# A change to a kernel

A Trainium2 kernel in raw Bass. Each change is traced through the code before it is run; then its result is given, and at the end why.

## The inputs

From the reference program:

~~~python
kernel_name = 'mk_prb_d1_jaxref_r4_e2b38f'
~~~

The reference program's inputs, by name, type and shape:

~~~text
L0_attn_hidden_states: float32 [2, 4096, 512]
L0_attn_Wq: float32 [512, 512]
L0_attn_Wk: float32 [512, 512]
L0_attn_Wv: float32 [512, 512]
L0_attn_Wb: float32 [512, 16]
L0_attn_o_norm_weight: float32 [32]
L0_attn_Wo: float32 [512, 512]
L0_ffn_gate_w: float32 [512, 1536]
L0_ffn_up_w: float32 [512, 1536]
L0_ffn_down_w: float32 [1536, 512]
L0_ffn_gate_scale: float32 [1536]
L0_ffn_up_scale: float32 [1536]
L0_ffn_down_scale: float32 [512]
~~~

## The kernel

This version passes the check below. Parts that the changes do not touch are left out, as marked.

~~~python
import concourse.bass as bass
from concourse import mybir
from contextlib import ExitStack
BATCH, LENGTH, DM = 2, 4096, 512
HEADS, DH = 16, 32
INNER = 1536
P = 128
SPAN_B = 256
SPANS = LENGTH // SPAN_B
TOK = BATCH * SPAN_B
TILES = TOK // P
CHUNK = 32
STEPS = SPAN_B // CHUNK
BC = BATCH * STEPS
QUADS = P // DH
MS = HEADS // QUADS
KT_ = DM // P
IC = INNER // P
LN_EPS = O_EPS = 1e-05
JOB_K, JOB_V, JOB_B, JOB_Q, JOB_WO, JOB_DN = 0, 4, 8, 9, 21, 41
PROJECTIONS = 13
XT_BANKS = [1, 2, 3, 1]
DENSE, XT_FIRST = 49, 4
DONE_XT = 44
TILED = 32
DONE_UW, DONE_CHAIN = 8, 16
V_STEPS, P_STEPS = 98, 61
FUSE_RING = 4
SPLIT = 11
LOW_FIRST = 3
OUT_AT = {7: 0, 9: 1, 11: 2, 14: 3}
FUSE_AT = {3: 3, 18: 4, 22: 5, 26: 6, 30: 7}
NEWTONS = 3
def gate_up_job(half):
    return 13 + half if half < 8 else 17 + half
def done_dense(job):
    return job if job < JOB_DN + 3 else DENSE - 1
def delta_block_kernel(nc: bass.Bass, x: bass.AP, wq: bass.AP, wk: bass.AP, wv: bass.AP, wb: bass.AP,
                       onw: bass.AP, wo: bass.AP, gate_w: bass.AP, up_w: bass.AP, down_w: bass.AP,
                       gate_s: bass.AP, up_s: bass.AP, down_s: bass.AP, out: bass.AP):
    F32, F16, BF16, I32 = mybir.dt.float32, mybir.dt.float16, mybir.dt.bfloat16, mybir.dt.int32
    ALU = mybir.AluOpType
    ACT = mybir.ActivationFunctionType
    AX = mybir.AxisListType.X
    x_v = x.rearrange("b (i h p) d -> b i p h d", h=2, p=P)
    out_v = out.rearrange("b (i h p) d -> b i p h d", h=2, p=P)
    ctx = ExitStack()
    with ctx:
        def sb(name, shape, dt=F32):
            return ctx.enter_context(nc.sbuf_tensor(name, shape, dt))
        def sem(name):
            return ctx.enter_context(nc.semaphore(name))
        w_hi = sb("w_hi", [P, KT_, 3 * DM + P], F16)
        w_lo = sb("w_lo", [P, KT_, 3 * DM + P], F16)
        wo_hi = sb("wo_hi", [P, MS, DM], F16)
        wo_lo = sb("wo_lo", [P, MS, DM], F16)
        wgu = sb("wgu", [P, KT_, 2 * INNER], F16)
        wd = sb("wd", [P, IC, DM], BF16)
        xs = sb("xs", [P, 2, TILES, DM])
        xt_hi = sb("xt_hi", [P, KT_, TOK], F16)
        xt_lo = sb("xt_lo", [P, KT_, TOK], F16)
        f_hi = sb("f_hi", [P, IC, TOK], F16)
        f_lo = sb("f_lo", [P, IC, TOK], F16)
        sg = sb("sg", [P, 2, TOK])
        fuse = sb("fuse", [P, FUSE_RING, TOK])
        kpv = sb("kpv", [P, 3, MS * BC * DH])
        qt = sb("qt", [P, MS * BC, DH])
        kq = sb("kq", [P, MS * BC, 2, CHUNK])
        at = sb("at", [P, 2048])
        mt = sb("mt", [P, 2048])
        outer_v = sb("outer_v", [P, 512])
        outer_p = sb("outer_p", [P, 256])
        state = sb("state", [P, BATCH, MS, DH])
        bt = sb("bt", [P, BC, CHUNK])
        tb = sb("tb", [P, MS, BC])
        beta = sb("beta", [P, MS * BC])
# ... lines 77 to 83 left out
        ident = sb("ident", [P, P])
        causal = sb("causal", [P, CHUNK])
        ones = sb("ones", [P, 1])
        neg_half = sb("neg_half", [P, MS * BC])
# ... lines 88 to 104 left out
        D = [ctx.enter_context(nc.psum_tensor(f"D{b}", [P, 512], F32)) for b in range(4)]
        T = [ctx.enter_context(nc.psum_tensor(f"T{b}", [P, 512], F32)) for b in range(4)]
        kt, pt, vt = (kpv[:, i, :].rearrange("p (n d) -> p n d", d=DH) for i in range(3))
        t_flat = qt[:, :, :].rearrange("p n d -> p (n d)")
        a_nat = at[:, :].rearrange("p (g n s) -> p g n s", g=2, n=32)
        t_prob = t_flat.rearrange("p (g i c) -> p g i c", g=2, i=CHUNK)
        m_prob = mt[:, :].rearrange("p (g j i) -> p g j i", g=2, j=CHUNK)
        tt = mt[:, :].rearrange("p (n t) -> p n t", t=CHUNK)
        xn = at[:, :].rearrange("p (j d) -> p j d", j=TILES)
        o_hi, o_lo = f_hi[:, IC - MS:, :], f_lo[:, IC - MS:, :]
        kq_flat = kq[:, :, :, :].rearrange("p n a t -> p (n a t)")
        o_t = kq_flat[:, 0:2048].rearrange("p (m n) -> p m n", m=MS)
        o_tok = kq_flat[:, 2048:4096]
# ... lines 118 to 123 left out
        dense_done, tiled_done = sem("dense_done"), sem("tiled_done")
# ... lines 125 to 141 left out
        m_ready, zero_ready, diag_ready, t_ready = sem("m_ready"), sem("zero_ready"), sem("diag_ready"), sem("t_ready")
        tt_ready, p_ready = sem("tt_ready"), sem("p_ready")
        u_ready, w_ready, r_ready, s_ready = sem("u_ready"), sem("w_ready"), sem("r_ready"), sem("s_ready")
        ws_read, qs_ready, otok_ready = sem("ws_read"), sem("qs_ready"), sem("otok_ready")
        sg_ready, f_ready, fhi_ready, flo_ready = sem("sg_ready"), sem("f_ready"), sem("fhi_ready"), sem("flo_ready")
        dn_ready, acc_ready, wo_added = sem("dn_ready"), sem("acc_ready"), sem("wo_added")
# ... lines 148 to 150 left out
        def at_span(it, par, per_span, n=0):
            return it * (2 * per_span) + (par * per_span + n)
        block = ctx.enter_context(nc.Block())
        @block.sync
        def _(sp):
# ... lines 156 to 163 left out
            for h in range(QUADS):
                sp.dma_start(onw4[32 * h:32 * h + 32, :], onw.rearrange("(d o) -> d o", o=1), allow_slow_non_contiguous=True).then_inc(small_loaded, 16)
            sp.dma_start(gs[:, :], gate_s.rearrange("(c p) -> p c", p=P), allow_slow_non_contiguous=True).then_inc(small_loaded, 16)
            sp.dma_start(us[:, :], up_s.rearrange("(c p) -> p c", p=P), allow_slow_non_contiguous=True).then_inc(small_loaded, 16)
            sp.dma_start(ds_row[:, :], down_s.partition_broadcast(P)).then_inc(small_loaded, 16)
            for n in range(12):
# ... lines 170 to 181 left out
            def load_x(span, par):
                for b in range(BATCH):
                    sp.dma_start(xs[:, par, 2 * b:2 * b + 2, :], x_v[b, span]).then_inc(x_loaded, 16)
            def store_y(span, par):
                for b in range(BATCH):
                    sp.dma_start(out_v[b, span], xs[:, par, 2 * b:2 * b + 2, :]).then_inc(y_stored, 16)
# ... lines 188 to 206 left out
        def _(pe):
            def quads(out, lhs, rhs, start=True, stop=True):
                for h in range(QUADS):
                    s = slice(32 * h, 32 * h + 32)
                    last = nc.tensor.matmul(out[s], lhs[s], rhs[s], start=start, stop=stop)
                return last
            def transpose_xn(j, bank):
                for k in range(KT_):
                    last = nc.tensor.transpose(D[bank][:, k * P:(k + 1) * P], xn[:, j, k * P:(k + 1) * P], ident[:, :])
                last.then_inc(dense_done, 1)
            def project_out(j, bank):
                n = 0
                for m in range(MS):
                    for o_part, w in ((o_hi, wo_hi), (o_lo, wo_hi), (o_hi, wo_lo)):
                        last = nc.tensor.matmul(D[bank][:, :], o_part[:, m, j * P:(j + 1) * P], w[:, m, :],
                                                start=n == 0, stop=n == 3 * MS - 1)
                        n += 1
                last.then_inc(dense_done, 1)
# ... lines 225 to 237 left out
            def two_spans(it):
                for par in range(2):
                    def since(per_span, n=0):
                        return at_span(it, par, per_span, n)
                    def take(job):
                        before = job - 4
                        if before < 0:
                            pe.wait_ge(*((dn_ready, since(TILES)) if job == 0 else (xt_lo_ready, since(TILES, TILES))))
                        elif before < JOB_V:
                            pe.wait_ge(k_raw, since(MS, before + 1))
# ... lines 248 to 255 left out
                        else:
                            half = before - (PROJECTIONS if before < JOB_WO else PROJECTIONS + TILES)
                            pe.wait_ge(f_ready if half % 2 else sg_ready, since(IC, half // 2 + 1))
                        return job % 4
                    pe.wait_ge(xt_lo_ready, since(TILES, TILES))
# ... lines 261 to 271 left out
                    def gate_up(half):
                        bank = take(gate_up_job(half))
                        ic, side = divmod(half, 2)
                        c = side * INNER + ic * P
                        for k in range(KT_):
                            nc.tensor.matmul(D[bank][:, :], wgu[:, k, c:c + P], xt_hi[:, k, :], start=k == 0, stop=False)
                            last = nc.tensor.matmul(D[bank][:, :], wgu[:, k, c:c + P], xt_lo[:, k, :],
                                                    start=False, stop=k == KT_ - 1)
                        last.then_inc(dense_done, 1)
                    def gram(g):
                        pe.wait_ge(kq_ready, since(MS, g // 2 + 1))
                        if g < 4:
                            pe.wait_ge(qs_ready if g < 2 else o_ready, since(STEPS))
                        else:
                            pe.wait_ge(p_ready, since(8, g - 3))
                        pe.nop(nofuse=True)
                        for n in range(8):
                            both = kq_flat.rearrange("p (n t) -> p n t", t=2 * CHUNK)[:, 8 * g + n, :]
                            last = quads(T[g % 4][:, 64 * n:64 * n + 64], both[:, 0:CHUNK], both)
                        last.then_inc(tiled_done, 1)
                    for g in range(8):
                        gram(g)
# ... lines 294 to 300 left out
                    for g in range(8):
                        pe.wait_ge(tt_ready, since(2, g // 4 + 1))
                        pe.wait_ge(*((u_ready, since(8, g - 3)) if g >= 4 else (p_ready, since(8, g + 5))))
                        pe.nop(nofuse=True)
                        for n in range(8):
                            pc = 8 * g + n
                            last = quads(T[g % 4][:, 64 * n:64 * n + 64], tt[:, pc, :], kpv[:, 0:3:2, pc * DH:(pc + 1) * DH])
                        last.then_inc(tiled_done, 1)
                        gate_up(16 + g)
                    def down(j, part):
                        bank = (JOB_DN + j) % 4
                        if j == 0:
                            pe.wait_ge(flo_ready, since(IC, 3 * part + 3))
                        for ic in range(3 * part, 3 * part + 3):
                            nc.tensor.matmul(D[bank][:, :], f_hi[:, ic, j * P:(j + 1) * P], wd[:, ic, :], start=ic == 0, stop=False)
                            last = nc.tensor.matmul(D[bank][:, :], f_lo[:, ic, j * P:(j + 1) * P], wd[:, ic, :],
                                                    start=False, stop=ic == IC - 1)
                        if part == 3:
                            last.then_inc(dense_done, 1)
                    for c in range(STEPS):
                        if c == 0:
                            pe.wait_ge(w_ready, since(8, 8))
                        pe.wait_ge(s_ready, since(STEPS, c))
                        pe.wait_ge(*((qs_ready, since(STEPS, c - 1)) if c >= 2 else (u_ready, since(8, 8))))
                        pe.nop(nofuse=True)
                        for b in range(BATCH):
                            for m in range(MS):
                                n, pc = b * MS + m, m * BC + b * STEPS + c
                                last = quads(T[c % 2][:, 64 * n:64 * n + 64], state[:, b, m, :],
                                             kq_flat[:, 64 * pc:64 * pc + 64])
                        last.then_inc(tiled_done, 1)
                        if c % 2 == 0:
                            take(JOB_DN + c // 2)
# ... lines 334 to 338 left out
                        for b in range(BATCH):
                            for m in range(MS):
                                n, pc = b * MS + m, m * BC + b * STEPS + c
                                last = quads(T[2 + c % 2][:, 64 * n:64 * n + 64], vt[:, pc, :],
                                             kpv[:, 0:2, pc * DH:(pc + 1) * DH])
                        last.then_inc(tiled_done, 1)
                        down(c // 2, 2 * (c % 2) + 1)
                        if c == STEPS - 2:
                            for j in range(TILES):
                                pe.wait_ge(xn_ready, since(TILES, TILES + j + 1))
                                pe.wait_ge(*((dn_ready, since(TILES, j + 1)) if j < 3 else (xt_lo_ready, since(TILES, TILES + 1))))
                                transpose_xn(j, XT_BANKS[j])
            two_spans(0)
# ... lines 352 to 359 left out
        def _(act):
            def evacuate_xt(j, bank):
                nc.scalar.activation(xt_hi[:, :, j * P:(j + 1) * P], D[bank][:, :].rearrange("p (k n) -> p k n", k=KT_),
                                     ACT.Copy).then_inc(xt_hi_ready, 1)
# ... lines 364 to 382 left out
            def o_squares(it, par):
                act.wait_ge(otok_ready, at_span(it, par, 1, 1))
                nc.scalar.activation(flat(pt), o_tok, ACT.Square, scale=q_scale[:, :]).then_inc(o_sq, 1)
            def o_high(it, par):
                act.wait_ge(ot_ready, at_span(it, par, 1, 1))
                nc.scalar.activation(o_hi, o_t, ACT.Copy).then_inc(ohi_ready, 1)
            def two_spans(it):
                for par in range(2):
                    def since(per_span, n=0):
                        return at_span(it, par, per_span, n)
                    def full(job):
                        act.wait_ge(dense_done, since(DENSE, XT_FIRST + done_dense(job) + 1))
                        return job % 4
# ... lines 396 to 408 left out
                    def high_part(ic):
                        act.wait_ge(f_ready, since(IC, ic + 1))
                        nc.scalar.activation(f_hi[:, ic, :], fuse[:, ic % FUSE_RING, :], ACT.Copy).then_inc(fhi_ready, 1)
                    def silu_gate(ic):
                        bank = full(gate_up_job(2 * ic))
                        nc.scalar.activation(sg[:, ic % 2, :], D[bank][:, :], ACT.Silu,
                                             scale=gs[:, ic:ic + 1]).then_inc(sg_ready, 1)
                        if ic % 8:
                            high_part(ic - 1)
                    def copy_u(g):
                        act.wait_ge(w_ready, since(8, g + 1))
                        nc.scalar.activation(vt[:, 8 * g:8 * g + 8, :],
                                             T[g % 4][:, :].rearrange("p (n a d) -> p n a d", n=8, a=2)[:, :, 1, :],
                                             ACT.Copy).then_inc(u_ready, 1)
# ... lines 423 to 442 left out
            o_high(SPANS // 2, 0)
        @block.gpsimd
        def _(pool):
            nc.gpsimd.memset(ident[:, :], 0.0).then_inc(consts, 1)
            pool.wait_ge(consts, 1)
            nc.gpsimd.affine_select(out=ident[:, :], in_=ident[:, :], compare_op=ALU.not_equal, fill=1.0, base=0,
                                    pattern=[[-1, P]], channel_multiplier=1).then_inc(consts, 1)
            nc.gpsimd.memset(neg_half[:, :], -0.5)
            nc.gpsimd.memset(pos_half[:, :], 0.5)
            nc.gpsimd.memset(ones[:, :], 1.0)
            nc.gpsimd.memset(sq_acc, 0.0)
            nc.gpsimd.memset(causal[:, :], 1.0).then_inc(consts, 1)
            pool.wait_ge(consts, 3)
            for h in range(QUADS):
                c = causal[32 * h:32 * h + 32, :]
                nc.gpsimd.affine_select(out=c, in_=c, compare_op=ALU.is_ge, fill=0.0, base=0,
                                        pattern=[[1, CHUNK]], channel_multiplier=-1).then_inc(consts, 1)
                pool.wait_ge(consts, 4 + h)
            pool.wait_ge(var_ready, 1)
            nc.gpsimd.tensor_tensor(rstd[:, :], var_e[:, :], neg_half[:, 0:TILES], ALU.pow).then_inc(rstd_ready, 1)
            pool.wait_ge(amax_ready, 5)
            nc.gpsimd.partition_all_reduce(amax_all[:, :], amax[:, :], P, bass.bass_isa.ReduceOp.absmax).then_inc(amax_summed, 1)
            for n in range(8):
                acc = sq_acc[:, (n % 2) * INNER:(n % 2 + 1) * INNER]
                pool.wait_ge(sq_ready, n + 1)
                if n:
                    pool.wait_ge(sq_added, n)
                nc.gpsimd.tensor_tensor(acc, acc, vt_flat[:, 0:INNER], ALU.add).then_inc(sq_added, 1)
            pool.wait_ge(bound2_ready, 1)
            nc.gpsimd.tensor_tensor(b_b[:, :], b_a[:, :], pos_half[:, :], ALU.pow).then_inc(bound_ready, 1)
            pool.wait_ge(ffn_ready, 1)
            def inverse_root(x, y, step, after_last):
                for n in range(NEWTONS):
                    if n:
                        after_last()
                    step(nc.gpsimd.tensor_tensor(newton[:, :], y, y, ALU.mult))
                    after_last()
                    step(nc.gpsimd.tensor_tensor(newton[:, :], newton[:, :], x, ALU.mult))
                    after_last()
                    step(nc.gpsimd.tensor_scalar(newton[:, :], newton[:, :], -0.5, 1.5, ALU.mult, ALU.add))
                    after_last()
                    last = nc.gpsimd.tensor_tensor(y, y, newton[:, :], ALU.mult)
                    if n < NEWTONS - 1:
                        step(last)
                return last
            def o_norm(it, par, step, after_last):
                pool.wait_ge(sso_ready, at_span(it, par, 1, 1))
                inverse_root(sso[:, :], ro[:, :], step, after_last).then_inc(ro_ready, 1)
            def o_low(it, par):
                pool.wait_ge(ohi_ready, at_span(it, par, 1, 1))
                nc.gpsimd.tensor_tensor(o_lo, o_t, o_hi, ALU.subtract).then_inc(olo_ready, 1)
            def two_spans(it):
                for par in range(2):
                    def since(per_span, n=0):
                        return at_span(it, par, per_span, n)
                    steps = [0]
                    def step(ins):
                        ins.then_inc(p_step, 1)
                        steps[0] += 1
                    def after_last():
                        pool.wait_ge(p_step, since(P_STEPS, steps[0]))
                        pool.nop(nofuse=True)
                    o_norm(it, par, step, after_last)
                    pool.wait_ge(ssk_ready, since(1, 1))
                    inverse_root(ssk[:, :], rk[:, :], step, after_last).then_inc(rk_ready, 1)
                    o_low(it, par)
                    def low_part(ic):
                        pool.wait_ge(fhi_ready, since(IC, ic + 1))
                        pool.nop(nofuse=True)
                        nc.gpsimd.tensor_tensor(f_lo[:, ic, :], fuse[:, ic % FUSE_RING, :], f_hi[:, ic, :],
                                                ALU.subtract).then_inc(flo_ready, 1)
                    pool.wait_ge(q_sq, since(MS, MS))
                    pool.wait_ge(kq_ready, since(MS, MS))
                    pool.nop(nofuse=True)
                    nc.gpsimd.memset(t_flat, 0.0).then_inc(zero_ready, 1)
                    for ic in range(LOW_FIRST):
                        low_part(ic)
                    pool.wait_ge(diag_ready, since(1, 1))
                    pool.wait_ge(m_ready, since(2, 2))
                    pool.nop(nofuse=True)
                    for j in range(SPLIT, CHUNK - 1):
                        rows, cols = CHUNK - 1 - j, j + 1 - SPLIT
                        shape = [P, 2, rows, cols]
                        tmp = outer_p[:, 0:2 * rows * cols].rearrange("p (g i c) -> p g i c", g=2, c=cols)
                        if j > SPLIT:
                            after_last()
                        step(nc.gpsimd.tensor_tensor(tmp, m_prob[:, :, j, j + 1:].unsqueeze(3).to_broadcast(shape),
                                                     t_prob[:, :, j, SPLIT:j + 1].unsqueeze(2).to_broadcast(shape), ALU.mult))
                        after_last()
                        rest = t_prob[:, :, j + 1:, SPLIT:j + 1]
                        ins = nc.gpsimd.tensor_tensor(rest, rest, tmp, ALU.subtract)
                        if j < CHUNK - 2:
                            step(ins)
                        else:
                            ins.then_inc(t_ready, 1)
                    for ic in range(LOW_FIRST, IC):
                        low_part(ic)
                    assert steps[0] == P_STEPS, steps
                    def add_down(j):
                        pool.wait_ge(dn_ready, since(TILES, j + 1))
                        pool.nop(nofuse=True)
                        nc.gpsimd.tensor_tensor(xs[:, par, j, :], xs[:, par, j, :], fuse[:, j % 2, :], ALU.add).then_inc(acc_ready, 1)
                    pool.wait_ge(var_ready, since(1, 2))
                    nc.gpsimd.tensor_tensor(rstd[:, :], var_e[:, :], neg_half[:, 0:TILES], ALU.pow).then_inc(rstd_ready, 1)
                    for j in range(TILES):
                        add_down(j)
            two_spans(0)
            with pool.Fori(1, SPANS // 2) as it:
                two_spans(it)
            count = [0]
            def last_step(ins):
                ins.then_inc(p_step, 1)
                count[0] += 1
            def after_last():
                pool.wait_ge(p_step, P_STEPS * SPANS + count[0])
            o_norm(SPANS // 2, 0, last_step, after_last)
            o_low(SPANS // 2, 0)
        @block.vector
        def _(dve):
            def layer_norm_stats(j, par):
                return nc.vector.bn_stats(stats[:, j, :], xs[:, par, j, :])
            def layer_norm_apply(j, par):
                return nc.vector.tensor_scalar(xn[:, j, :], xs[:, par, j, :], mv[:, j, 0:1], rstd[:, j:j + 1],
                                               ALU.subtract, ALU.mult)
            def low_xt(j, bank):
                nc.vector.tensor_tensor(xt_lo[:, :, j * P:(j + 1) * P], D[bank][:, :].rearrange("p (k n) -> p k n", k=KT_),
                                        xt_hi[:, :, j * P:(j + 1) * P], ALU.subtract).then_inc(xt_lo_ready, 1)
            done = [0]
            def one(ins):
                ins.then_inc(set_v, 1)
                done[0] += 1
                dve.wait_ge(set_v, done[0])
            dve.wait_ge(x_loaded, 32)
            for j in range(TILES):
# ... lines 577 to 583 left out
            for j in range(TILES):
                dve.wait_ge(xt_hi_ready, j + 1)
                low_xt(j, XT_BANKS[j])
            flat = lambda t: t[:, :, :].rearrange("p n d -> p (n d)")
            one(nc.vector.memset(w_hi[:, :, 3 * DM:], 0.0))
            one(nc.vector.memset(w_lo[:, :, 3 * DM:], 0.0))
# ... lines 590 to 592 left out
            for n, src in enumerate((flat(qt), flat(kt), flat(vt), wb_raw[:, :, :].rearrange("p k c -> p (k c)"), flat(pt))):
                dve.wait_ge(w_loaded[n], 16)
                nc.vector.tensor_reduce(amax[:, n:n + 1], src, AX, ALU.max, apply_absolute_value=True).then_inc(amax_ready, 1)
            dve.wait_ge(amax_summed, 1)
            one(nc.vector.tensor_scalar(amax_all[:, :], amax_all[:, :], 2.0 ** -100, None, ALU.max))
            one(nc.vector.tensor_scalar(amax_e[:, :].bitcast(I32), amax_all[:, :].bitcast(I32), 0x7F800000, None, ALU.bitwise_and))
            one(nc.vector.tensor_scalar(w_scale[:, :].bitcast(I32), amax_e[:, :].bitcast(I32), -1.0, float((254 + 13) << 23),
                                        ALU.mult, ALU.add))
            one(nc.vector.tensor_scalar(w_inv[:, :].bitcast(I32), amax_e[:, :].bitcast(I32), float(13 << 23), None, ALU.subtract))
            one(nc.vector.tensor_scalar(q_scale[:, :], w_inv[:, 0:1], float(DH) ** -0.5, None, ALU.mult))
            nc.vector.tensor_scalar(w_inv[:, 3:4], w_inv[:, 3:4], 0.5, None, ALU.mult).then_inc(scales_ready, 1)
            wb_out = lambda w: w[:, :, 3 * DM:].rearrange("p k (h q) -> p k h q", q=32)[:, :, :, 0:MS]
            wb_in = wb_raw[:, :, :].rearrange("p k (m h) -> p k h m", h=QUADS)
            for k in range(KT_):
                one(nc.vector.tensor_scalar(wb_out(w_hi)[:, k], wb_in[:, k], w_scale[:, 3:4], None, ALU.mult))
            for k in range(KT_):
                ins = nc.vector.scalar_tensor_tensor(wb_out(w_lo)[:, k], wb_in[:, k], w_scale[:, 3:4], wb_out(w_hi)[:, k],
                                                     ALU.mult, ALU.subtract)
            ins.then_inc(proj_ready, 1)
            for n, src in enumerate((qt, kt, vt)):
                dve.wait_ge(hi_ready, n + 1)
                nc.vector.scalar_tensor_tensor(w_lo[:, :, n * DM:(n + 1) * DM],
                                               flat(src).rearrange("p (k c) -> p k c", k=KT_), w_scale[:, n:n + 1],
                                               w_hi[:, :, n * DM:(n + 1) * DM], ALU.mult, ALU.subtract).then_inc(proj_ready, 1)
            dve.wait_ge(hi_ready, 4)
            nc.vector.scalar_tensor_tensor(wo_lo[:, :, :], flat(pt).rearrange("p (k c) -> p k c", k=KT_), w_scale[:, 4:5],
                                           wo_hi[:, :, :], ALU.mult, ALU.subtract).then_inc(proj_ready, 1)
            dve.wait_ge(proj_ready, 5)
            def round_piece(n):
                w, c = raw[n % 2], magic[n % 2]
                dve.wait_ge(stage_loaded[n % 2], 16 * (n // 2 + 1))
                one(nc.vector.tensor_scalar(c.bitcast(I32), w.bitcast(I32), 0x7F800000, None, ALU.bitwise_and))
                one(nc.vector.tensor_scalar(c, c, 2.0 ** -6, 1.5 * 2.0 ** 20, ALU.max, ALU.mult))
                one(nc.vector.tensor_tensor(w, w, c, ALU.add))
                return w, c
            for n in range(8):
                w, c = round_piece(n)
                nc.vector.tensor_tensor(wgu[:, n // 2, (n % 2) * INNER:(n % 2 + 1) * INNER], w, c, ALU.subtract).then_inc(wgu_ready, 1)
                dve.wait_ge(wgu_ready, n + 1)
            dve.wait_ge(norms_full, 1)
# ... lines 633 to 643 left out
            for n in range(8, 12):
                w, c = round_piece(n)
                one(nc.vector.tensor_tensor(w, w, c, ALU.subtract))
                for i in range(3):
                    ic = 3 * (n - 8) + i
                    ins = nc.vector.tensor_scalar(wd[:, ic, :], w[:, i * DM:(i + 1) * DM], row_inv[:, ic:ic + 1], None, ALU.mult)
                ins.then_inc(wd_ready, 1)
                dve.wait_ge(wd_ready, n - 7)
            one(nc.vector.memset(state[:, :, :, :], 0.0))
# ... lines 653 to 658 left out
            def o_by_token(it, par):
                dve.wait_ge(o_ready, at_span(it, par, STEPS))
                nc.vector.transpose(o_tok, flat(qt)).then_inc(otok_ready, 1)
            def root_guess(x, y):
                return nc.vector.tensor_scalar(y.bitcast(I32), x.bitcast(I32), -0.5, float(0x5F3759DF), ALU.mult, ALU.add)
            def o_sums(it, par, after, step):
                dve.wait_ge(o_sq, at_span(it, par, 1, 1))
                after(step(nc.vector.tensor_reduce(sso[:, :], pt[:, :, :], AX, ALU.add)))
                after(step(nc.vector.scalar_tensor_tensor(sso[:, :], sso[:, :], 1.0 / DH, ssq[:, :], ALU.mult, ALU.add)))
                root_guess(sso[:, :], ro[:, :]).then_inc(sso_ready, 1)
            def o_scale(it, par, step):
                dve.wait_ge(ro_ready, at_span(it, par, 1, 1))
                o3 = o_tok.rearrange("p (n d) -> p n d", d=DH)
                return step(nc.vector.scalar_tensor_tensor(o3, o3, q_scale[:, :], per_token(ro), ALU.mult, ALU.mult))
            def two_spans(it):
                for par in range(2):
                    def since(per_span, n=0):
                        return at_span(it, par, per_span, n)
                    steps = [0]
                    def step(ins):
                        ins.then_inc(v_step, 1)
                        steps[0] += 1
                        return steps[0]
                    def after(n):
                        dve.wait_ge(v_step, since(V_STEPS, n))
                    def full(job):
                        dve.wait_ge(dense_done, since(DENSE, XT_FIRST + done_dense(job) + 1))
                        return job % 4
                    def group(t, m):
                        return flat(t)[:, m * TOK:(m + 1) * TOK]
                    def to_tokens(job, dst, ready):
                        bank = full(job)
                        nc.vector.transpose(dst, D[bank][:, :]).then_inc(ready, 1)
                    def to_width(m, side):
                        src = (kt, qt)[side]
                        ins = nc.vector.transpose(kq[:, m * BC:(m + 1) * BC, side, :], group(src, m).rearrange("p (n d) -> p n d", d=DH))
                        if side:
                            ins.then_inc(kq_ready, 1)
                    def q_sum(m):
                        dve.wait_ge(q_sq, since(MS, m + 1))
                        step(nc.vector.tensor_reduce(ssq[:, m * BC:(m + 1) * BC], pt[:, m * BC:(m + 1) * BC, :], AX, ALU.add))
                    o_by_token(it, par)
                    to_tokens(JOB_K + 0, group(kt, 0), k_raw)
                    to_tokens(JOB_K + 1, group(kt, 1), k_raw)
                    o_sums(it, par, after, step)
                    to_tokens(JOB_K + 2, group(kt, 2), k_raw)
                    to_tokens(JOB_K + 3, group(kt, 3), k_raw)
                    n = o_scale(it, par, step)
                    dve.wait_ge(k_sq, since(1, 1))
                    k_sum = step(nc.vector.tensor_reduce(ssk[:, :], at[:, :].rearrange("p (n d) -> p n d", d=DH), AX, ALU.add))
                    after(k_sum)
                    k_sum = step(nc.vector.tensor_scalar(ssk[:, :], ssk[:, :], 1e-24, None, ALU.max))
                    after(k_sum)
                    root_guess(ssk[:, :], rk[:, :]).then_inc(ssk_ready, 1)
                    to_tokens(JOB_V + 0, group(vt, 0), v_raw)
                    nc.vector.transpose(kq_flat[:, 0:2048], o_tok).then_inc(ot_ready, 1)
                    for m in range(1, MS):
                        to_tokens(JOB_V + m, group(vt, m), v_raw)
                    dve.wait_ge(rk_ready, since(1, 1))
                    n = step(nc.vector.scalar_tensor_tensor(kt[:, :, :], kt[:, :, :], w_inv[:, 1:2], per_token(rk), ALU.mult, ALU.mult))
                    to_tokens(JOB_B, bt[:, :, :].rearrange("p c q -> p (c q)"), b_raw)
                    after(n)
                    dve.wait_ge(olo_ready, since(1, 1))
                    for m in range(MS):
                        to_width(m, 0)
                    dve.wait_ge(tb_ready, since(1, 1))
                    step(nc.vector.tensor_scalar(beta[:, :], tb[:, :, :].rearrange("p m c -> p (m c)"), 0.5, 0.5, ALU.mult, ALU.add))
                    for m in range(MS):
                        to_tokens(JOB_Q + m, group(qt, m), q_raw)
                        dve.wait_ge(q_raw, since(MS, m + 1))
                        to_width(m, 1)
                        if m:
                            q_sum(m - 1)
                    q_sum(MS - 1)
                    after(steps[0])
                    step(nc.vector.tensor_scalar(ssq[:, :], ssq[:, :], 1e-24, O_EPS, ALU.max, ALU.mult))
                    def fuse_tile(ic):
                        bank = full(gate_up_job(2 * ic + 1))
                        dve.wait_ge(sg_ready, since(IC, ic + 1))
                        dve.wait_ge(flo_ready, since(IC, max(0, ic + 1 - FUSE_RING)))
                        nc.vector.scalar_tensor_tensor(fuse[:, ic % FUSE_RING, :], D[bank][:, :], usf[:, ic:ic + 1], sg[:, ic % 2, :],
                                                       ALU.mult, ALU.mult).then_inc(f_ready, 1)
                    def read_gram(g):
                        dve.wait_ge(tiled_done, since(TILED, g + 1))
                        both = T[g % 4][:, :].rearrange("p (n a t) -> p n a t", n=8, a=2)
                        n0 = 8 * (g % 4)
                        step(nc.vector.tensor_tensor(a_nat[:, g // 4, n0:n0 + 8, :], both[:, :, 0, :],
                                                     beta[:, 8 * g:8 * g + 8].unsqueeze(2).to_broadcast([P, 8, CHUNK]), ALU.mult))
                        nc.vector.tensor_tensor(pt[:, 8 * g:8 * g + 8, :], both[:, :, 1, :],
                                                causal[:, :].unsqueeze(1).to_broadcast([P, 8, CHUNK]), ALU.mult).then_inc(p_ready, 1)
                    def by_problem(s):
                        after(steps[0])
                        nc.vector.transpose(m_prob[:, s], a_nat[:, s].rearrange("p n j -> p j n")).then_inc(m_ready, 1)
                    def solve_step(j):
                        rows, cols = CHUNK - 1 - j, min(j + 1, SPLIT)
                        shape = [P, 2, rows, cols]
                        tmp = outer_v[:, 0:2 * rows * cols].rearrange("p (g i c) -> p g i c", g=2, c=cols)
                        after(steps[0])
                        n = step(nc.vector.tensor_tensor(tmp, m_prob[:, :, j, j + 1:].unsqueeze(3).to_broadcast(shape),
                                                         t_prob[:, :, j, 0:cols].unsqueeze(2).to_broadcast(shape), ALU.mult))
                        after(n)
                        rest = t_prob[:, :, j + 1:, 0:cols]
                        step(nc.vector.tensor_tensor(rest, rest, tmp, ALU.subtract))
                    def t_transposed(s):
                        nc.vector.transpose(tt[:, 32 * s:32 * s + 32, :].rearrange("p n t -> p t n"), t_prob[:, s]).then_inc(tt_ready, 1)
                    def add_out(j):
                        bank = full(JOB_WO + j)
                        y = xs[:, 1 - par, j, :]
                        nc.vector.scalar_tensor_tensor(y, D[bank][:, :], w_inv[:, 4:5], y, ALU.mult, ALU.add).then_inc(wo_added, 1)
                    for g in range(8):
                        read_gram(g)
                        if g == 3:
                            dve.wait_ge(zero_ready, since(1, 1))
                            for s in range(2):
                                ins = nc.vector.transpose(t_flat[:, 1024 * s:1024 * (s + 1):CHUNK + 1], beta[:, 32 * s:32 * s + 32])
                            ins.then_inc(diag_ready, 1)
                        if g == 4:
                            by_problem(0)
                        if g in (2, 4, 6):
                            fuse_tile(g // 2 - 1)
                    by_problem(1)
                    dve.wait_ge(m_ready, since(2, 2))
                    dve.wait_ge(acc_ready, since(TILES, 0))
                    dve.wait_ge(diag_ready, since(1, 1))
                    for j in range(CHUNK - 1):
                        solve_step(j)
                        if j in OUT_AT:
                            add_out(OUT_AT[j])
                        if j in FUSE_AT:
                            fuse_tile(FUSE_AT[j])
                    after(steps[0])
                    dve.wait_ge(t_ready, since(1, 1))
                    t_transposed(0)
                    t_transposed(1)
                    for g in range(8):
                        dve.wait_ge(tiled_done, since(TILED, DONE_UW + g + 1))
                        nc.vector.transpose(kq[:, 8 * g:8 * g + 8, 0, :],
                                            T[g % 4][:, :].rearrange("p (n a d) -> p n a d", n=8, a=2)[:, :, 0, :]).then_inc(w_ready, 1)
                        if g in (2, 4, 6):
                            fuse_tile(7 + g // 2)
                    fuse_tile(IC - 1)
                    def read_down(j):
                        bank = full(JOB_DN + j)
                        if j == 0:
                            dve.wait_ge(flo_ready, since(IC, IC))
                        dve.wait_ge(acc_ready, since(TILES, max(0, j - 1)))
                        nc.vector.tensor_tensor(fuse[:, j % 2, :], D[bank][:, :], ds_row[:, :], ALU.mult).then_inc(dn_ready, 1)
                    for c in range(STEPS):
                        halves = lambda bank: bank[:, :].rearrange("p (b m a t) -> p b m a t", b=BATCH, m=MS, a=2)
                        blocks = lambda tmp: tmp[:, 0:256].rearrange("p (b m t) -> p b m t", b=BATCH, m=MS)
                        dve.wait_ge(tiled_done, since(TILED, DONE_CHAIN + 2 * c + 1))
                        nc.vector.transpose(blocks(outer_v), halves(T[c % 2])[:, :, :, 0, :]).then_inc(ws_read, 1)
                        if c == 0:
                            dve.wait_ge(u_ready, since(8, 8))
                        dve.wait_ge(ws_read, since(STEPS, c + 1))
                        u = u_v[:, :, c]
                        nc.vector.tensor_tensor(u, u, blocks(outer_v), ALU.subtract).then_inc(r_ready, 1)
                        if c == 0:
                            dve.wait_ge(x_loaded, since(32, 64))
                            dve.nop(nofuse=True)
                            step(layer_norm_stats(0, 1 - par))
                            step(layer_norm_stats(1, 1 - par))
                        elif c == 1:
                            step(layer_norm_stats(2, 1 - par))
                            step(layer_norm_stats(3, 1 - par))
                        elif c == 2:
                            after(steps[0])
                            dve.nop(nofuse=True)
                            for j in range(TILES):
                                step(nc.vector.bn_aggr(mv[:, j, :], stats[:, j, :]))
                            after(steps[0])
                            nc.vector.tensor_scalar(var_e[:, :], mv[:, :, 1], LN_EPS, None, ALU.add).then_inc(var_ready, 1)
                        elif c in (3, 4):
                            dve.wait_ge(rstd_ready, since(1, 2))
                            for j in (2 * c - 6, 2 * c - 5):
                                layer_norm_apply(j, 1 - par).then_inc(xn_ready, 1)
                        dve.wait_ge(tiled_done, since(TILED, DONE_CHAIN + 2 * c + 2))
                        n = step(nc.vector.transpose(blocks(outer_p), halves(T[2 + c % 2])[:, :, :, 0, :]))
                        after(n)
                        nc.vector.tensor_tensor(state[:, :, :, :], state[:, :, :, :], blocks(outer_p), ALU.add).then_inc(s_ready, 1)
                        dve.wait_ge(qs_ready, since(STEPS, c + 1))
                        nc.vector.tensor_tensor(ot_v[:, :, c], ot_v[:, :, c], halves(T[2 + c % 2])[:, :, :, 1, :],
# ... lines 841 to 847 left out
                    read_down(3)
                    assert steps[0] == V_STEPS, steps
            two_spans(0)
            with dve.Fori(1, SPANS // 2) as it:
                two_spans(it)
            o_by_token(SPANS // 2, 0)
            count = [0]
            def last_step(ins):
                ins.then_inc(v_step, 1)
                count[0] += 1
                return count[0]
            def last_after(n):
                dve.wait_ge(v_step, V_STEPS * SPANS + n)
            o_sums(SPANS // 2, 0, last_after, last_step)
            last_after(o_scale(SPANS // 2, 0, last_step))
            nc.vector.transpose(kq_flat[:, 0:2048], o_tok).then_inc(ot_ready, 1)
            dve.wait_ge(acc_ready, TILES * SPANS)
            for j in range(TILES):
                dve.wait_ge(dense_done, XT_FIRST + SPANS * DENSE + j + 1)
                y = xs[:, 1, j, :]
                nc.vector.scalar_tensor_tensor(y, D[j][:, :], w_inv[:, 4:5], y, ALU.mult, ALU.add).then_inc(wo_added, 1)
_INS = ['L0_attn_hidden_states', 'L0_attn_Wq', 'L0_attn_Wk', 'L0_attn_Wv', 'L0_attn_Wb', 'L0_attn_o_norm_weight',
        'L0_attn_Wo', 'L0_ffn_gate_w', 'L0_ffn_up_w', 'L0_ffn_down_w', 'L0_ffn_gate_scale', 'L0_ffn_up_scale',
        'L0_ffn_down_scale']
def kernel(**inputs):
# ... lines 873 to 878 left out
    for name in _INS:
        a = _np.ascontiguousarray(inputs[name])
        arrays[f"in_{name}_dram"] = a
        args.append(nc.dram_tensor(f"in_{name}_dram", a.shape, _mybir.dt.from_np(a.dtype), kind="ExternalInput").ap())
    out = nc.dram_tensor("out_0_dram", (BATCH, LENGTH, DM), _mybir.dt.float32, kind="ExternalOutput").ap()
# ... lines 884 to 887 left out
~~~

## The check

Each version is built for the chip and then run in the instruction-level simulator with its race detector on. The run must end, and the outputs must be finite and agree with the reference within bounds. A version can fail by a data race, a semaphore race, a deadlock, NaN or inf, wrong values, a read of memory that it has not written, or a refusal by the build. The simulator fills memory that was never written with NaN and refuses most reads of bytes that still belong to an earlier tile.

## Change 1, to the kernel above

~~~diff
--- before.py
+++ after.py
@@ -24,12 +24,15 @@
 DONE_XT = 44
 TILED = 32
 DONE_UW, DONE_CHAIN = 8, 16
-V_STEPS, P_STEPS = 98, 61
+V_STEPS, P_STEPS = 160, 100
 FUSE_RING = 4
 SPLIT = 11
-LOW_FIRST = 3
-OUT_AT = {7: 0, 9: 1, 11: 2, 14: 3}
-FUSE_AT = {3: 3, 18: 4, 22: 5, 26: 6, 30: 7}
+LOW_FIRST = 4
+LOW_AT = {18: 1, 30: 2}
+LEAD = 8
+OUT_AT = {10: 0, 12: 1, 14: 2, 17: 3}
+FUSE_AT = {8: 3, 20: 4, 24: 5, 28: 6, 32: 7}
+W_AT = {34: 0, 36: 1, 38: 2}
 NEWTONS = 3
 def gate_up_job(half):
     return 13 + half if half < 8 else 17 + half
@@ -515,26 +518,33 @@
                     pool.wait_ge(kq_ready, since(MS, MS))
                     pool.nop(nofuse=True)
                     nc.gpsimd.memset(t_flat, 0.0).then_inc(zero_ready, 1)
-                    for ic in range(LOW_FIRST):
-                        low_part(ic)
+                    low_part(0)
                     pool.wait_ge(diag_ready, since(1, 1))
-                    pool.wait_ge(m_ready, since(2, 2))
-                    pool.nop(nofuse=True)
-                    for j in range(SPLIT, CHUNK - 1):
-                        rows, cols = CHUNK - 1 - j, j + 1 - SPLIT
-                        shape = [P, 2, rows, cols]
-                        tmp = outer_p[:, 0:2 * rows * cols].rearrange("p (g i c) -> p g i c", g=2, c=cols)
-                        if j > SPLIT:
+                    for s in range(2):
+                        pool.wait_ge(m_ready, since(2, s + 1))
+                        if s:
+                            pool.wait_ge(t_ready, since(2, 1))
+                        pool.nop(nofuse=True)
+                        for j in range(SPLIT, CHUNK - 1):
+                            rows, cols = CHUNK - 1 - j, j + 1 - SPLIT
+                            shape = [P, rows, cols]
+                            tmp = outer_p[:, 0:rows * cols].rearrange("p (i c) -> p i c", c=cols)
+                            if j > SPLIT:
+                                after_last()
+                            step(nc.gpsimd.tensor_tensor(tmp, m_prob[:, s, j, j + 1:].unsqueeze(2).to_broadcast(shape),
+                                                         t_prob[:, s, j, SPLIT:j + 1].unsqueeze(1).to_broadcast(shape), ALU.mult))
                             after_last()
-                        step(nc.gpsimd.tensor_tensor(tmp, m_prob[:, :, j, j + 1:].unsqueeze(3).to_broadcast(shape),
-                                                     t_prob[:, :, j, SPLIT:j + 1].unsqueeze(2).to_broadcast(shape), ALU.mult))
-                        after_last()
-                        rest = t_prob[:, :, j + 1:, SPLIT:j + 1]
-                        ins = nc.gpsimd.tensor_tensor(rest, rest, tmp, ALU.subtract)
-                        if j < CHUNK - 2:
-                            step(ins)
-                        else:
-                            ins.then_inc(t_ready, 1)
+                            rest = t_prob[:, s, j + 1:, SPLIT:j + 1]
+                            ins = nc.gpsimd.tensor_tensor(rest, rest, tmp, ALU.subtract)
+                            if j < CHUNK - 2:
+                                step(ins)
+                            else:
+                                ins.then_inc(t_ready, 1)
+                            if s == 0 and j in LOW_AT:
+                                low_part(LOW_AT[j])
+                        if s == 0:
+                            for ic in range(1 + len(LOW_AT), LOW_FIRST):
+                                low_part(ic)
                     for ic in range(LOW_FIRST, IC):
                         low_part(ic)
                     assert steps[0] == P_STEPS, steps
@@ -749,51 +759,70 @@
                     def by_problem(s):
                         after(steps[0])
                         nc.vector.transpose(m_prob[:, s], a_nat[:, s].rearrange("p n j -> p j n")).then_inc(m_ready, 1)
-                    def solve_step(j):
-                        rows, cols = CHUNK - 1 - j, min(j + 1, SPLIT)
-                        shape = [P, 2, rows, cols]
-                        tmp = outer_v[:, 0:2 * rows * cols].rearrange("p (g i c) -> p g i c", g=2, c=cols)
-                        after(steps[0])
-                        n = step(nc.vector.tensor_tensor(tmp, m_prob[:, :, j, j + 1:].unsqueeze(3).to_broadcast(shape),
-                                                         t_prob[:, :, j, 0:cols].unsqueeze(2).to_broadcast(shape), ALU.mult))
-                        after(n)
-                        rest = t_prob[:, :, j + 1:, 0:cols]
-                        step(nc.vector.tensor_tensor(rest, rest, tmp, ALU.subtract))
+                    solved = [0, 0]
+                    columns = lambda j: (CHUNK - 1 - j, min(j + 1, SPLIT))
+                    def row_products(s, j):
+                        shape = [P, *columns(j)]
+                        tmp = outer_v[:, 256 * s:256 * s + shape[1] * shape[2]].rearrange("p (i c) -> p i c", c=shape[2])
+                        after(solved[s])
+                        solved[s] = step(nc.vector.tensor_tensor(tmp, m_prob[:, s, j, j + 1:].unsqueeze(2).to_broadcast(shape),
+                                                                 t_prob[:, s, j, 0:shape[2]].unsqueeze(1).to_broadcast(shape), ALU.mult))
+                    def off_rows(s, j):
+                        rows, cols = columns(j)
+                        tmp = outer_v[:, 256 * s:256 * s + rows * cols].rearrange("p (i c) -> p i c", c=cols)
+                        rest = t_prob[:, s, j + 1:, 0:cols]
+                        after(solved[s])
+                        solved[s] = step(nc.vector.tensor_tensor(rest, rest, tmp, ALU.subtract))
+                    def solve_steps(j0, j1):
+                        for j in range(j0, j1):
+                            row_products(0, j)
+                            off_rows(0, j)
                     def t_transposed(s):
+                        after(solved[s])
+                        dve.wait_ge(t_ready, since(2, s + 1))
                         nc.vector.transpose(tt[:, 32 * s:32 * s + 32, :].rearrange("p n t -> p t n"), t_prob[:, s]).then_inc(tt_ready, 1)
+                    def read_w(g):
+                        dve.wait_ge(tiled_done, since(TILED, DONE_UW + g + 1))
+                        nc.vector.transpose(kq[:, 8 * g:8 * g + 8, 0, :],
+                                            T[g % 4][:, :].rearrange("p (n a d) -> p n a d", n=8, a=2)[:, :, 0, :]).then_inc(w_ready, 1)
                     def add_out(j):
                         bank = full(JOB_WO + j)
                         y = xs[:, 1 - par, j, :]
                         nc.vector.scalar_tensor_tensor(y, D[bank][:, :], w_inv[:, 4:5], y, ALU.mult, ALU.add).then_inc(wo_added, 1)
                     for g in range(8):
                         read_gram(g)
+                        if g in (2, 4, 6):
+                            fuse_tile(g // 2 - 1)
                         if g == 3:
                             dve.wait_ge(zero_ready, since(1, 1))
                             for s in range(2):
                                 ins = nc.vector.transpose(t_flat[:, 1024 * s:1024 * (s + 1):CHUNK + 1], beta[:, 32 * s:32 * s + 32])
                             ins.then_inc(diag_ready, 1)
-                        if g == 4:
                             by_problem(0)
-                        if g in (2, 4, 6):
-                            fuse_tile(g // 2 - 1)
+                            dve.wait_ge(diag_ready, since(1, 1))
+                            dve.wait_ge(m_ready, since(2, 1))
+                        if g > 3:
+                            solve_steps(LEAD * (g - 4) // 4, LEAD * (g - 3) // 4)
                     by_problem(1)
+                    dve.wait_ge(acc_ready, since(TILES, 0))
                     dve.wait_ge(m_ready, since(2, 2))
-                    dve.wait_ge(acc_ready, since(TILES, 0))
-                    dve.wait_ge(diag_ready, since(1, 1))
-                    for j in range(CHUNK - 1):
-                        solve_step(j)
+                    for j in range(LEAD, CHUNK - 1 + LEAD):
+                        sets = [(s, j - s * LEAD) for s in range(2) if j - s * LEAD < CHUNK - 1]
+                        for s, i in sets:
+                            row_products(s, i)
+                        for s, i in sets:
+                            off_rows(s, i)
                         if j in OUT_AT:
                             add_out(OUT_AT[j])
                         if j in FUSE_AT:
                             fuse_tile(FUSE_AT[j])
-                    after(steps[0])
-                    dve.wait_ge(t_ready, since(1, 1))
-                    t_transposed(0)
+                        if j == CHUNK - 1:
+                            t_transposed(0)
+                        if j in W_AT:
+                            read_w(W_AT[j])
                     t_transposed(1)
-                    for g in range(8):
-                        dve.wait_ge(tiled_done, since(TILED, DONE_UW + g + 1))
-                        nc.vector.transpose(kq[:, 8 * g:8 * g + 8, 0, :],
-                                            T[g % 4][:, :].rearrange("p (n a d) -> p n a d", n=8, a=2)[:, :, 0, :]).then_inc(w_ready, 1)
+                    for g in range(len(W_AT), 8):
+                        read_w(g)
                         if g in (2, 4, 6):
                             fuse_tile(7 + g // 2)
                     fuse_tile(IC - 1)
~~~

### Trace

**Step 1. Hunks in order.**
- Constants: V_STEPS 98→160, P_STEPS 61→100, LOW_FIRST 4; new LOW_AT, LEAD=8, W_AT; OUT_AT and FUSE_AT shifted.
- Pool: low_part(0) alone goes first. The solve is split by set s, with shapes [P, rows, cols] in outer_p and `t_ready` incremented twice per span. low_part(1) and (2) sit inside set 0, low_part(3) after it.
- Vector: the solve is split by set, with outer_v halves at 256*s and a `solved` list. by_problem(0) moves to g==3, set 0 leads by 8, t_transposed(0) comes at j==31, and read_w(0..2) at j=34, 36, 38.

**Step 2. Do the step totals agree?**
Pool: inverse_root gives 3*3+2=11, twice 22. Each set has 20 products and 19 counted subtractions, 39. 22+78=100, which matches the assert.
Vector before the grams: o_sums 2, o_scale 1, k 2, kt scale 1, beta 1, q_sum 4, ssq 1, total 12. Grams add 8. The solve adds 2*31*2=124. The chain adds 4 stats, 4 bn_aggr and 8 transposes, 16. The total is 160, as asserted.

**Step 3. Is every (s, j) solved once, in order?**
`solve_steps(LEAD * (g - 4) // 4, LEAD * (g - 3) // 4)` gives 0-2, 2-4, 4-6, 6-8 for g=4..7, set 0 only. The main loop is range(8, 39). At j=8: (0,8), (1,0). At j=30: (0,30), (1,22). At j=31: (1,23) alone. At j=38: (1,30). Both sets cover 0..30. t_transposed(0) at j==31 follows the last set-0 step.

**Step 4. Shapes and sizes.**
`m_prob[:, s, j, j + 1:].unsqueeze(2)` is [P, rows, 1]; the t_prob factor with unsqueeze(1) is [P, 1, cols]. Both broadcast to [P, rows, cols]. Vector's largest product is at j=10, 21*11=231, which fits 256, so the outer_v halves [0:256] and [256:512] do not meet. Pool's largest is (31-j)(j-10) = 110 at j=20, below 256. All operands are SBUF fp32 starting at partition 0, legal for Pool and Vector, and no quadrant mismatch arises.

**Step 5. Same-engine hazards on Vector.**
The Trainium skill, on VectorE's DRAIN, says that it does not make a same-engine read-after-write safe, so each pair needs a wait. row_products(0, j) records its step in solved[0]; off_rows begins with `after(solved[s])`, so tmp is complete. The next row_products(0, j+1) waits for that subtraction before reading row j+1 and overwriting tmp. Set 1 has its own number and half.
First trip of set 0: solved[0]=0, so that wait is empty. Its inputs are m_prob[:,0] and the diagonal, and `dve.wait_ge(diag_ready, since(1, 1))` with `m_ready, since(2, 1)` stand before it. First trip of set 1: m_ready 2 is waited on after by_problem(1), and the diagonal was already awaited. Both are covered.

**Step 6. Does by_problem(0) at g==3 read all it needs?**
read_gram(0..3) write a_nat[:, 0, 0:32]; `after(steps[0])` includes gram 3's step. by_problem(1) follows gram 7 and its own after. They write mt[0:1024] and mt[1024:2048]. Any previous-span PE reads of tt ended before tiled_done values that Vector has long since waited on.

**Step 7. Pool's solve.**
At s=0 it waits for diag_ready and m_ready 1; reads and writes stay in set 0, columns 11 and up. Vector stays in columns 0..10, so no element is shared. Column recurrences are independent, and rows below 11 are zero in Pool's columns.
At s=1, j=11 there is no after_last. Could its product overwrite outer_p while set 0's last subtraction reads it? That subtraction (j=30) carries `ins.then_inc(t_ready, 1)`, and Pool waits `t_ready, since(2, 1)`, so the reuse is ordered. t_ready values per span are 1 and 2, with at_span(it, par, 2, n) keeping the base right.

**Step 8. tt aliases m_prob: can t_transposed(0) destroy m_prob still in use?**
It writes mt[0:1024], exactly m_prob[:, 0]. Vector's own readers end with after(solved[0]); Pool's end with t_ready 1, because its last product precedes that subtraction through after_last. Set 1 remains in mt[1024:2048]. t_transposed(1) is guarded by t_ready 2 and solved[1]. The alias is safe.

**Step 9. Early UW and read_w.**
PE for g<4 needs tt_ready 1 and p_ready g+5: tt[:, 0:32] is complete and T[g] has been drained of gram g+4. It reads kt and vt, which the solve does not touch. read_w(0) waits for tiled_done 9, hence all eight grams, the readers of kq, are done before kq side 0 is overwritten. copy_u(g) waits for w_ready g+1, so Scalar and Vector do not meet in one bank; PE returns to T[0] at g=4 only after u_ready 1. UW 4..7 need tt_ready 2, after t_transposed(1), and read_w(3..7) come after it.

**Step 10. Can the new order deadlock?**
From gate_up_job, jobs 21..24 are WO, 25..40 gate_up(8..23). The order in which PE issues them is partly left out (two_spans, take); numeric order is taken.
- fuse_tile(3), j=8: needs job 20, hence f_ready 2. Present.
- add_out(3), j=17: job 24 reuses the bank of half 7, needs f_ready 4, given at j=8.
- fuse_tile(4), j=20: job 26, after add_out(1) at j=12; flo_ready 1 from low_part(0).
- fuse_tile(5), j=24: job 28, after add_out(3); flo_ready 2 from low_part(1) in Pool's set 0, which needs only f_ready 2 through Scalar.
- fuse_tile(6), j=28: flo_ready 3 from low_part(2), needing f_ready 3, given at g=6.
- fuse_tile(7), j=32: flo_ready 4 from low_part(3), after Pool set 0 but before set 1; it needs f_ready 4 and silu_gate(4), job 25, following add_out(0).
- UW 0 follows job 32, which needs f_ready 6, given at j=24. UW 2 follows gate_up(17), job 34, needing f_ready 7 from j=28. Thus read_w(2) at j=38 can proceed.
- fuse_tile(8) needs low_part(4), after Pool's set 1, whose m_ready 2 was already given.
No cycle appears.

**Step 11. Moved waits and leftovers.**
`acc_ready, since(TILES, 0)` still precedes add_out, the writer of xs[:, 1-par]. The fuse ring is guarded by the unchanged flo_ready wait. In the chain, outer_v and outer_p are rewritten only after solved[1] and t_ready 2. Later writes to qt come after w_ready 8. Does any other engine wait on t_ready with the old count? Printed lines show only Pool and Vector using it; Scalar's and PE's omitted lines cannot be checked.

**Step 12. Weighing.**
Counts, ring guards and aliases all close. The riskiest new access is t_transposed(0) writing over m_prob[:, 0] while set 1 still runs; `dve.wait_ge(t_ready, since(2, s + 1))` with after(solved[s]) closes it. The forecast is a pass, with some doubt left for omitted lines.

Verdict before the run: it passes the check (chance of passing: 88 in 100).

### Result

The version deadlocked.

~~~text
DeadlockException: Deadlock detected!
simulate(): machine quiescent with 27 timeline(s) still parked — deadlock:
  core 0 I-101: parked on SemWait { wait: SyncWait { sync_type: semaphore, id: 162, ant_name: Some("wo_added"), wait_mode: sem_ge_reg, wait_value: None, wait_reg: Some("SP_tmp_98") }, receive_overhead_ns: 0 }
  core 0 I-10537: parked on SemWait { wait: SyncWait { sync_type: semaphore, id: 154, ant_name: Some("qs_ready"), wait_mode: sem_ge_imm, wait_value: Some(1), wait_reg: None }, receive_overhead_ns: 7 }
  core 0 I-1356: parked on SemWait { wait: SyncWait { sync_type: semaphore, id: 151, ant_name: Some("r_ready"), wait_mode: sem_ge_imm, wait_value: Some(2), wait_reg: None }, receive_overhead_ns: 12 }
  core 0 I-7281: parked on SemWait { wait: SyncWait { sync_type: semaphore, id: 157, ant_name: Some("f_ready"), wait_mode: sem_ge_imm, wait_value: Some(12), wait_reg: None }, receive_overhead_ns: 8 }
[cut]
~~~

## Trying a fix

The visible part of the cut message shows a wait for `f_ready` 12, fitting Scalar's `high_part(11)`, one for `qs_ready` 1, fitting Vector's first chain step, and one for `r_ready` 2, likely PE's next step. `f_ready` counts calls of `fuse_tile`. The calls make tiles 0-2 in the grams, 3-7 through `FUSE_AT`, 9 and 10 at g = 4 and 6, and 11 last: eleven. Tile 8 belonged to g = 2 in `if g in (2, 4, 6):`, but `for g in range(len(W_AT), 8):` now starts at 3. Scalar, the likely source of `qs_ready`, therefore waits forever for the twelfth, and the chain stops behind it. The repair must restore tile 8 between tiles 7 and 9. Running all eight g and skipping only the reads already made keeps its old place after `t_transposed(1)`. The other tile, read and low-part lists are complete.

~~~diff
--- before.py
+++ after.py
@@ -822,6 +822,7 @@
                             read_w(W_AT[j])
                     t_transposed(1)
-                    for g in range(len(W_AT), 8):
-                        read_w(g)
+                    for g in range(8):
+                        if g >= len(W_AT):
+                            read_w(g)
                         if g in (2, 4, 6):
                             fuse_tile(7 + g // 2)
~~~

Tile 8 brings `f_ready` to 12 per span, and the reads still run once each. Its waits can be met: job 34 follows UW 1, `sg_ready` 9 follows job 33, and `flo_ready` 5 comes from `low_part(4)` after Pool's set 1. `fuse_tile` counts no step, so 160 stands. The remaining risk is a race, or a wait in left-out lines, that the deadlock hid; the order otherwise matches the passing kernel's, so a pass is likely. Chance of passing: 88 in 100.

The patched version passed the check.

The run confirms that one call was missing: `f_ready` now reaches what its waiters need. The simulator passed it; it was not run on a chip. This is a cure: it adds no wait beyond the lost tile's own and gives up no part of the change. The forecast's "the order otherwise matches the passing kernel's" is too wide: `read_w(0)` to `read_w(2)` now precede `t_transposed(1)`, as the change intends.

## Why change 1 failed

The deciding rule comes from the code: a wait for at least a count passes only once that many increments have come, so each must be issued where that wait does not hold it back. Before the change `for g in range(8)` ran the read and the conditional tile call in one trip, so its range set the trips of both. The change made the read a function and moved only the read. A chip should hang too: nothing else printed raises `f_ready`, and Vector's next span, which would, stands behind its wait for `qs_ready`; this was not run.

The trace in hindsight. Step 10 went wrong at "fuse_tile(8) needs low_part(4), after Pool's set 1". It took the call as issued and asked only what it needs. Expanding `range(len(W_AT), 8)` and keeping the g that the condition admits, then comparing the number of tiles with IC = 12, would have shown the loss before the run.

Step 9 visited the split loop but checked the reads and not the tile calls beside them. Step 2's total of 160 is right yet blind here, because `fuse_tile` increments `f_ready` and not `v_step`. "No cycle appears" in step 10 rests on that call: without it the twelfth increment lies in Vector's next span, behind the wait for `qs_ready`, which likely comes from Scalar behind its wait for `f_ready` 12. Step 12's "Counts, ring guards and aliases all close" is therefore false: `f_ready` gets eleven of its twelve increments per span, and the trace never totalled it.

To carry over. When a change moves some trips of a loop elsewhere, list every call of the old body by trip number and find each one in the new code. Then total the increments of each semaphore per span against its largest wait, since an assert on another counter does not cover it.
